# FFN gate rows staged in SBUF and stored per chunk, with the modulation buffers laid out anew

A Trainium2 kernel in raw Bass, reviewed for correctness before it was run.

## The reference

~~~python
import numpy as np
import jax
import jax.numpy as jnp
def _softmax(x, axis=-1):
    return jax.nn.softmax(x, axis=axis)
def _gelu(x):
    return jax.nn.gelu(x, approximate=True)
def _silu(x):
    return jax.nn.silu(x)
def _sigmoid(x):
    return jax.nn.sigmoid(x)
def _layernorm(x, axis=-1, eps=1e-05):
    m = jnp.mean(x, axis=axis, keepdims=True)
    v = jnp.var(x, axis=axis, keepdims=True)
    return (x - m) / jnp.sqrt(v + eps)
def _scatter_add(tgt, idx, src, axis=0):
    return tgt.at[idx].add(src)
def _segment_sum(src, seg, n):
    return jax.ops.segment_sum(src, seg, n)
kernel_name = 'mk_adaln_d1_jaxref_r4_ee8f5a'
def setup_inputs(seed: int=0):
    np.random.seed(seed)
    _w = jnp.asarray
    def _L0_attn_setup():
        import jax, jax.numpy as jnp
        import numpy as np
        DIM = 256
        HEADS = 16
        HEAD_DIM = DIM // HEADS
        SCALE = float(HEAD_DIM ** (-0.25))
        ROPE_BASE = 10000.0
        def apply_rope(x):
            B, N, H, D = x.shape
            half = D // 2
            inv_freq = 1.0 / ROPE_BASE ** (jnp.arange(half, dtype=jnp.float32) / half)
            freqs = jnp.arange(N, dtype=jnp.float32)[:, None] * inv_freq[None, :]
            cos = jnp.cos(freqs)[None, :, None, :].astype(x.dtype)
            sin = jnp.sin(freqs)[None, :, None, :].astype(x.dtype)
            x1, x2 = (x[..., :half], x[..., half:])
            return jnp.concatenate([x1 * cos - x2 * sin, x1 * sin + x2 * cos], axis=-1)
        key = jax.random.key(seed)
        k1, k2, k3 = jax.random.split(key, 3)
        x = jax.random.normal(k1, (4, 1024, DIM), dtype=jnp.float32)
        w_qkv = jax.random.normal(k2, (DIM, 3 * DIM), dtype=jnp.float32) * 0.02
        w_out = jax.random.normal(k3, (DIM, DIM), dtype=jnp.float32) * 0.02
        return {'x': x, 'w_qkv': w_qkv, 'w_out': w_out}
    _L0_attn_in = _L0_attn_setup()
    def _L0_ffn_setup():
        import jax, jax.numpy as jnp
        import numpy as np
        B, S, D, H, E = (2, 512, 256, 1024, 8)
        key = jax.random.key(seed)
        k0, k1, k2, k3 = jax.random.split(key, 4)
        x = jax.random.normal(k0, (B, S, D), dtype=jnp.float32)
        router_w = jax.random.normal(k1, (E, D), dtype=jnp.float32) * 0.02
        w1 = jax.random.normal(k2, (E, D, H), dtype=jnp.float32) * 0.02
        w2 = jax.random.normal(k3, (E, H, D), dtype=jnp.float32) * 0.02
        return {'x': x, 'router_w': router_w, 'w1': w1, 'w2': w2}
    _L0_ffn_in = _L0_ffn_setup()
    _L0_c = _w((lambda *s: np.random.randn(*s).astype(np.float32) * 0.05)(8, 256))
    _L0_wmod = _w((lambda *s: np.random.randn(*s).astype(np.float32) * 0.05)(256, 6 * 256) * 256 ** (-0.5))
    _d = {'L0_attn_x': _L0_attn_in['x'], 'L0_attn_w_qkv': _L0_attn_in['w_qkv'], 'L0_attn_w_out': _L0_attn_in['w_out'], 'L0_ffn_router_w': _L0_ffn_in['router_w'], 'L0_ffn_w1': _L0_ffn_in['w1'], 'L0_ffn_w2': _L0_ffn_in['w2'], 'L0_c': _L0_c, 'L0_wmod': _L0_wmod}
    _x0 = _d['L0_attn_x']
    _d['L0_attn_x'] = jax.random.normal(jax.random.fold_in(jax.random.key(seed), 1), (8, 512, 256), dtype=_x0.dtype)
    del _x0
    return _d
def reference(L0_attn_x, L0_attn_w_qkv, L0_attn_w_out, L0_ffn_router_w, L0_ffn_w1, L0_ffn_w2, L0_c, L0_wmod):
    def _L0_attn_ref(x, w_qkv, w_out):
        import jax, jax.numpy as jnp
        import numpy as np
        DIM = 256
        HEADS = 16
        HEAD_DIM = DIM // HEADS
        SCALE = float(HEAD_DIM ** (-0.25))
        ROPE_BASE = 10000.0
        def apply_rope(x):
            B, N, H, D = x.shape
            half = D // 2
            inv_freq = 1.0 / ROPE_BASE ** (jnp.arange(half, dtype=jnp.float32) / half)
            freqs = jnp.arange(N, dtype=jnp.float32)[:, None] * inv_freq[None, :]
            cos = jnp.cos(freqs)[None, :, None, :].astype(x.dtype)
            sin = jnp.sin(freqs)[None, :, None, :].astype(x.dtype)
            x1, x2 = (x[..., :half], x[..., half:])
            return jnp.concatenate([x1 * cos - x2 * sin, x1 * sin + x2 * cos], axis=-1)
        B, N, D = x.shape
        qkv = x @ w_qkv
        q, k, v = jnp.split(qkv, 3, axis=-1)
        q = q.reshape(B, N, HEADS, HEAD_DIM)
        k = k.reshape(B, N, HEADS, HEAD_DIM)
        v = v.reshape(B, N, HEADS, HEAD_DIM)
        q = apply_rope(q)
        k = apply_rope(k)
        q = jax.nn.elu(q * SCALE) + 1.0
        k = jax.nn.elu(k * SCALE) + 1.0
        qT = jnp.moveaxis(q, 1, 0)
        kT = jnp.moveaxis(k, 1, 0)
        vT = jnp.moveaxis(v, 1, 0)
        kv0 = jnp.zeros((B, HEADS, HEAD_DIM, HEAD_DIM), dtype=q.dtype)
        ks0 = jnp.zeros((B, HEADS, HEAD_DIM), dtype=q.dtype)
        def step(carry, qkv_t):
            kv, ks = carry
            qt, kt, vt = qkv_t
            kv = kv + jnp.einsum('bhd,bhm->bhdm', kt, vt)
            ks = ks + kt
            denom = jnp.maximum(jnp.einsum('bhd,bhd->bh', qt, ks), 1e-06)
            out_t = jnp.einsum('bhd,bhdm->bhm', qt, kv) / denom[..., None]
            return ((kv, ks), out_t)
        _, outT = jax.lax.scan(step, (kv0, ks0), (qT, kT, vT))
        out = jnp.moveaxis(outT, 0, 1).reshape(B, N, D)
        return out @ w_out
    def _L0_ffn_ref(x, router_w, w1, w2):
        import jax, jax.numpy as jnp
        import numpy as np
        B, S, D, H, E = (2, 512, 256, 1024, 8)
        b, s, d = x.shape
        e = router_w.shape[0]
        xf = x.reshape(-1, d)
        probs = jax.nn.softmax(xf @ router_w.T, axis=-1)
        topv, topi = jax.lax.top_k(probs, 2)
        topv = topv / (topv.sum(axis=-1, keepdims=True) + 1e-09)
        cw = (jax.nn.one_hot(topi, e, dtype=xf.dtype) * topv[..., None]).sum(axis=1)
        h = jax.nn.gelu(jnp.einsum('td,edh->teh', xf, w1), approximate=False)
        y = jnp.einsum('teh,ehd->ted', h, w2)
        out = jnp.einsum('te,ted->td', cw, y)
        return out.reshape(b, s, d)
    x = L0_attn_x
    mod = (_silu(L0_c) @ L0_wmod).reshape(L0_c.shape[0], 6, 1, -1)
    sa, ca, ga, sb, cb, gb = (mod[:, 0], mod[:, 1], mod[:, 2], mod[:, 3], mod[:, 4], mod[:, 5])
    ga = (2 * (ga >= 0) - 1) * jnp.maximum(jnp.abs(ga), 0.25)
    gb = (2 * (gb >= 0) - 1) * jnp.maximum(jnp.abs(gb), 0.25)
    h = _layernorm(x, axis=-1) * (1 + ca) + sa
    x = x + ga * _L0_attn_ref(h, L0_attn_w_qkv, L0_attn_w_out)
    h = _layernorm(x, axis=-1) * (1 + cb) + sb
    x = x + gb * _L0_ffn_ref(h, L0_ffn_router_w, L0_ffn_w1, L0_ffn_w2)
    return x
_drawn_inputs = setup_inputs
def setup_inputs(seed=0):
    import zlib
    import numpy as np
    out = dict(_drawn_inputs(seed))
    spreads = {}
    factors = {'L0_attn_w_qkv': 8.0,
     'L0_attn_w_out': 8.0,
     'L0_ffn_router_w': 3.299,
     'L0_ffn_w1': 2.946,
     'L0_ffn_w2': 2.867,
     'L0_c': 2.839,
     'L0_wmod': 2.832}
    for name, (base, spread) in spreads.items():
        noise = np.random.default_rng([zlib.crc32(name.encode()), seed]).standard_normal(out[name].shape)
        drawn = base * np.exp(spread * noise) if base else spread * noise
        out[name] = jnp.asarray(drawn.astype(out[name].dtype))
    for name, factor in factors.items():
        out[name] = (out[name] * factor).astype(out[name].dtype)
    return out
~~~

## The kernel before

This version passed the check below.

Parts that the change does not touch are left out, as marked.

~~~python
from contextlib import ExitStack
import numpy as np
import concourse.bass as bass
from concourse import mybir
ALU = mybir.AluOpType
ACT = mybir.ActivationFunctionType
AX_X = mybir.AxisListType.X
F32 = mybir.dt.float32
F16 = mybir.dt.float16
BF16 = mybir.dt.bfloat16
I32 = mybir.dt.int32
U32 = mybir.dt.uint32
P = 128
B, S, D = 8, 512, 256
NH, HD = 16, 16
E, H = 8, 1024
KT = D // P
MT = H // P
CPB = S // P
NC = B * CPB
T = B * S
VW = HD + 1
HG = 8
EW = KT * H
PIECE = 2 * EW // CPB
CUT = PIECE // 2
MAXB = (2 * T + E * (P - 1)) // P
UC = 8
TB = -(-MAXB // UC) * UC
LN_EPS = 1e-5
MASKED = -1e30
DEN_MIN = 1e-6
TOP_EPS = 1e-9
GATE_MIN = 0.25
WS = 64.0
Q_SCALE = float(HD ** -0.25)
ORDER_PE = (("aT", 4), ("ear", 3), ("sc1", 3), ("pj", 4), ("hT", 0), ("h2T", 6), ("pv0", 3), ("Tk", 2), ("pv1", 3),
            ("v", 0), ("state", 2), ("Tq", 2), ("lg", 6), ("sc0", 2), ("qk", 0))
ORDER_DVE = (("st", 0), ("st2", 5), ("mv", 0), ("mv2", 5), ("ve", 0), ("stl", 3), ("f", 2), ("nb", 0), ("sl0", 3),
             ("alo", 4), ("rope", 1), ("t1", 4), ("sl1", 3), ("hlo", 0), ("wlo", 2), ("den", 3), ("rec", 3),
             ("vlo", 0), ("at", 3))
ORDER_POOL = (("rs", 0), ("xm", 0), ("h", 0), ("slo", 2), ("R", 1), ("xm2", 5), ("x1", 4), ("h2", 5))
ORDER_ACT = (("exp", 2), ("sh0", 3), ("xn", 0), ("ahi", 4), ("shi", 2), ("sh1", 3), ("xn2", 5), ("hhi", 0),
             ("whi", 1), ("kTs", 2), ("h2Te", 6), ("vhi", 0), ("sth", 2), ("qTs", 2), ("lge", 6))
ORDER_SP = (("ldx", 0), ("ld", 2), ("ro", 6), ("so", 5), ("moda", 1), ("modg", 5), ("modb", 6), ("gb", 3))
NORM2 = 5
BOTH_NORMS = ("ve", "rs", "nb")
LAG_C = 2
NOWHERE = 2 * T
GB = 8
AHEAD = 5
class At:
    def __init__(self, b, c, unroll):
        self.unroll, self.b, self.c = unroll, b + c // unroll, c % unroll
        self.n = self.b * unroll + self.c
        self.p = self.c % 2
        self.pairs = self.b * (unroll // 2) + self.c // 2
    def slot(self, count):
        return self.c % count, self.b * (self.unroll // count) + self.c // count
    def back(self, k):
        return At(self.b, self.c - k, self.unroll)
    def inside(self, count):
        return not isinstance(self.n, int) or 0 <= self.n < count
def wait(eng, sem, value, most=None):
    if isinstance(value, int):
        if most is not None:
            value = min(value, most)
        if value <= 0:
            return
    eng.wait_ge(sem, value)
def adaln_block(nc, x, w_qkv, w_out, router_w, w1, w2, c_in, wmod, rope_cos, rope_sin, out):
    ctx = ExitStack()
    with ctx:
        def sb(name, shape, dt=F32):
            return ctx.enter_context(nc.sbuf_tensor(name, shape, dt))
        def sem(name):
            return ctx.enter_context(nc.semaphore(name))
        bank = [ctx.enter_context(nc.psum_tensor(f"bank{i}", [P, 512], F32)) for i in range(3)]
        hidden = [ctx.enter_context(nc.psum_tensor(f"hidden{g}", [P, 2, 512], F32)) for g in range(2)]
        bank += [hidden[g][:, i, :] for g in range(2) for i in range(2)]
        bank.append(ctx.enter_context(nc.psum_tensor("bank7", [P, 512], F32)))
        mod_d = nc.dram_tensor("mod_rows", (B, 6 * D), F32, kind="Internal").ap()
        rows_d = nc.dram_tensor("ffn_rows", (T, 2 * D), F32, kind="Internal").ap()
        w1s = [[[sb(f"w1{part}_k{k}_{g}", [P, E * CUT], F16) for g in range(2)] for k in range(KT)]
               for part in ("hi", "lo")]
        w2s = [sb(f"w2_{j}", [P, E * 2 * CUT], F16) for j in range(MT // 2)]
        stage = sb("stage", [P, 2, PIECE])
        ident = sb("ident", [P, P])
        ident16 = sb("ident16", [P, P], F16)
        ident_b = sb("ident_b", [P, P], BF16)
        later = sb("later", [P, P], BF16)
        before = sb("before", [P, P], F16)
        ones = sb("ones", [P, P], F16)
        minus_half = sb("minus_half", [P, 2])
        cos_t = sb("cos_t", [P, CPB, HD // 2])
        sin_t = sb("sin_t", [P, CPB, 2, HD // 2])
        wqhi = sb("wqhi", [P, KT, 3 * D], F16)
        wqlo = sb("wqlo", [P, KT, 3 * D], F16)
        wohi = sb("wohi", [P, KT, D], F16)
        wolo = sb("wolo", [P, KT, D], F16)
        rw32 = sb("rw32", [P, KT, E])
        am = sb("am", [P, 2, 2, 4 * P])
        am_flat = am[:, :, :, :].rearrange("p g o n -> p (g o n)")
        mod_a, mod_b = (am_flat[:, i * 4 * D:(i + 1) * 4 * D] for i in range(2))
        mod_g = sb("mod_g", [P, 2 * D])
        logits = sb("logits", [P, E, NC])
        xt = sb("xt", [P, 2 * CPB * D])
        st = sb("st", [P, 2, 6])
        mv = sb("mv", [P, 2, 2])
        var = sb("var", [P, 2])
        rstd = sb("rstd", [P, 2])
        nb = sb("nb", [P, 2])
        h = sb("h", [P, D])
        hT = sb("hT", [P, 2, 2, D], F16)
        ra = sb("ra", [P, 2 * D])
        rb = sb("rb", [P, 2 * D])
        feat = sb("feat", [P, 2 * D])
        v16 = sb("v16", [P, CPB, 2, NH, VW], F16)
        qst = sb("qst", [P, NH, 4, HD], F16)
        kst = sb("kst", [P, NH, 4, HD], F16)
        qstT = sb("qstT", [P, 8 * P], F16)
        kstT = sb("kstT", [P, 8 * P], F16)
        amhi = sb("amhi", [P, 2, 2, 4 * P], F16)
        amlo = sb("amlo", [P, 2, 2, 4 * P], F16)
        state = sb("state", [P, 2, 2, NH * VW], F16)
        den = sb("den", [P, NH])
        attn = sb("attn", [P, D])
        aT = sb("aT", [P, 2, D], F16)
        x1 = sb("x1", [P, 2, D])
# ... lines 130 to 153 left out
        yw = x1
        b_place = am_flat[:, 0:2 * 4 * P].rearrange(
            "p (w k i t) -> p w k i t", w=2, k=2, i=2)
        b_block = amhi[:, :, :, :].rearrange("p g o n -> p (g o n)").bitcast(F32)[:, 0:2 * 4 * TB].rearrange(
# ... lines 158 to 162 left out
            half = t.shape[1] // 2
            return t[:, half:2 * half].bitcast(F32)[0:rows, lo:lo + n]
        wmod_raw = [[late(w2s[(k * 3 + j) // 4], (k * 3 + j) % 4 * 512, 512) for j in range(3)] for k in range(KT)]
        wq_raw = [late(w2s[1], 1024, 3 * D), late(w2s[2], 0, 3 * D)]
        wo_raw = late(w2s[2], 768, KT * D).rearrange("p (k n) -> p k n", k=KT)
        rw_raw = late(w2s[2], 1280, D, E)
        c_raw = late(w2s[2], 1536, D, B)
        c_exp = late(w2s[2], 1792, KT * B).rearrange("p (k b) -> p k b", k=KT)
        mod_s = (late(w2s[3], 0, 4 * D, B), late(w1s[1][0][0], 0, 2 * D, B))
        iota_i = late(w2s[3], 1152, P).bitcast(I32)
        tile_i = late(w2s[3], 1280, NC).bitcast(I32)
        cT = late(w2s[3], 1312, KT * B).rearrange("p (k b) -> p k b", k=KT)
        gate_s = late(w1s[1][0][0], 512, 2 * D, B).rearrange("p (q n) -> p q n", q=2)
        gate_a = late(w1s[1][0][1], 0, 2 * D, B).rearrange("p (q n) -> p q n", q=2)
        def counters(prefix, names):
            return {k: sem(prefix + k) for k in names.split()}
        a_ = counters("a_", "st mv ve rs nb xn xm h hT hhi hlo v vhi vlo qk rope R exp f shi slo Tq qTs Tk kTs"
                            " state sth stl ear sc0 sh0 sl0 sc1 sh1 sl1 pv0 pv1 den rec at aT ahi alo pj"
                            " t1 x1 st2 mv2 xn2 xm2 h2 h2T h2Te lg lge whi wlo")
        s_x = [sem(f"s_x{c}") for c in range(CPB)]
        s_moda = sem("s_moda")
        s_modb = sem("s_modb")
        s_modg = sem("s_modg")
        s_gb = sem("s_gb")
        s_w = [sem("s_w0"), sem("s_w1")]
        s_out = [sem("s_out0"), sem("s_out1")]
        s_row = [sem("s_row0"), sem("s_row1")]
        s_ld = {k: sem("s_ld_" + k) for k in ("c", "wmod0", "wmod", "wq", "wo", "rw", "cos", "sin")}
        s_pool = sem("s_pool")
        s_dve = sem("s_dve")
        s_pe = sem("s_pe")
        s_act = sem("s_act")
        s_ms = sem("s_ms")
        b_ = counters("b_", "block place rhs mm")
        s_carry = sem("s_carry")
        c_ = counters("c_", "gi xh xl xT xTe hA hB lA lB sA sB gA gB glA glB y yl ys yw")
        s_g = [sem(f"s_g{q}") for q in range(GB)]
        s_sc = sem("s_sc")
        x_rows = x.rearrange("b s d -> (b s) d")
        out_rows = out.rearrange("b s d -> (b s) d")
        w1_v = w1.rearrange("e (k p) h -> p e k h", p=P)
        w2_v = w2.rearrange("e (m p) d -> p e m d", p=P)
        MOD = {k: i * D for i, k in enumerate(("sa", "ca", "ga", "sb", "cb", "gb"))}
        def x_slot(a):
            return xt[:, bass.ds((a.b % 2) * (CPB * D) + a.c * D, D)]
        def own(t, u):
            return t.rearrange("p (j u w) -> p j u w", u=2, w=VW)[64 * u:64 * u + 64, :, u, :]
        def steps_of(order, works):
            def step(a):
                for name, lag in order:
                    m = a.back(lag)
                    if m.inside(NC + NORM2 if name in BOTH_NORMS else NC):
                        works[name](m)
            return step
        def steps_a(eng, step, order, after=None, when=0):
            for c in range(2 * CPB):
                step(At(0, c, CPB))
                if c == when and after:
                    after()
            with eng.Fori(2, B - 1) as b:
# ... lines 223 to 242 left out
        class Chain:
            def __init__(self, eng, sem_):
                self.eng, self.sem, self.n = eng, sem_, 0
            def __call__(self, ins):
                self.n += 1
                ins.then_inc(self.sem, 1)
                self.eng.wait_ge(self.sem, self.n)
        def piece(a, part, half):
            if a.c < KT:
                return w1s[part][a.c][half][:, bass.ds(a.b * CUT, CUT)].rearrange("p (m n) -> p m n", m=2)
            return w2s[2 * (a.c - KT) + half][:, bass.ds(a.b * 2 * CUT, 2 * CUT)].rearrange(
                "p (m q n) -> p m q n", m=2, q=2)[:, :, part, :]
        def staged(a, half):
# ... lines 256 to 262 left out
        marks = {}
        def carry(eng):
            eng.sem_inc(s_carry, 1)
        POOL_CONST = 18
        POOL_IDENT = 2
        ACT_EXP, ACT_W, ACT_EXP2 = 1, 4, 5
        MOD_BANK = (1, 5, 6)
        PE_C, PE_MOD_A, PE_MOD, PE_RANK, PE_TABLE = 1, 2, 3, 4, 5
        @block.vector
        def _(dve):
# ... lines 273 to 281 left out
            for k, add in (("sa", 0.0), ("ca", 1.0)):
                o = MOD[k]
                link(v.tensor_scalar(mod_s[0][:, o:o + D], bank[MOD_BANK[0]][0:B, o:o + D], add, None, ALU.add))
            marks["mod_a"] = link.n
            dve.wait_ge(s_pool, POOL_CONST)
            def weights_of_attention():
# ... lines 288 to 293 left out
            def rest_of_modulation():
# ... lines 295 to 302 left out
                link(v.tensor_scalar(gate_s, gates, 0.0, -1e30, ALU.is_lt, ALU.mult))
                for q, k in enumerate(("ga", "gb")):
                    o = MOD[k]
                    link(v.scalar_tensor_tensor(out=mod_s[o // (4 * D)][:, o % (4 * D):o % (4 * D) + D],
                                                in0=gate_s[:, q, :], scalar=GATE_MIN, in1=gate_a[:, q, :],
                                                op0=ALU.add, op1=ALU.max))
                for q, (k, add) in enumerate((("sb", 0.0), ("cb", 1.0))):
                    o = MOD[k]
                    link(v.tensor_scalar(mod_s[o // (4 * D)][:, o % (4 * D):o % (4 * D) + D], rows[:, 1 + q, :],
                                         add, None, ALU.add))
# ... lines 313 to 315 left out
            def mean_var(m, k, ready, done):
                wait(dve, a_[ready], m.n + 1)
                carry(dve)
                v.bn_aggr(mv[:, k, :], st[:, k, :]).then_inc(a_[done], 1)
            def steadied(m):
# ... lines 321 to 333 left out
            def h_rest(m):
                wait(dve, a_["hhi"], m.n + 1)
                v.tensor_tensor(hT[:, m.p, 1, :], bank[0][:, 0:D], hT[:, m.p, 0, :], ALU.subtract)\
                    .then_inc(a_["hlo"], 1)
                if isinstance(m.n, int) and m.n == 0:
                    weights_of_attention()
            def v_low(m):
# ... lines 341 to 345 left out
            def rope(m):
                wait(dve, a_["qk"], m.n + 1)
                if isinstance(m.n, int) and m.n == 0:
                    dve.wait_ge(s_ld["cos"], 16)
                    dve.wait_ge(s_ld["sin"], 16)
# ... lines 351 to 490 left out
            link(v.tensor_tensor(fits, nblk_c.rearrange("p (u e) -> p u e", u=1).broadcast_to([P, TB, E]),
                                 iota_f[:, 0:TB].rearrange("p (j u) -> p j u", u=1).broadcast_to([P, TB, E]),
                                 ALU.is_le))
            link(v.tensor_reduce(cwT[:, :], fits, AX_X, ALU.add))
# ... lines 495 to 501 left out
            G = TB // UC
# ... lines 503 to 508 left out
            def two_chunks(a):
                def slots_of(u, n):
                    return slot_f[:, u, :, bass.ds(2 * a.n, 2)].rearrange("p k (i u) -> p k i u", u=1)\
                        .broadcast_to([P, 2, 2, n])
                def numbers(n):
                    return iota_f[:, 0:n].rearrange("p (k i t) -> p k i t", k=1, i=1).broadcast_to([P, 2, 2, n])
                wait(dve, b_["rhs"], a.n - 1)
                v.tensor_tensor(b_block[:, a.p, :, :, :], numbers(TB), slots_of(0, TB), ALU.is_equal)\
# ... lines 517 to 529 left out
            def load_gi(m):
                q, used = m.slot(GB)
                wait(dve, s_g[q], 16 * used)
                v.tensor_copy(gi[:, q:q + 1], gidx[:, bass.ds(m.n, 1)]).then_inc(c_["gi"], 1)
            for c in range(AHEAD):
                load_gi(At(0, c, UC))
# ... lines 536 to 543 left out
            def step_c(a):
                m = a.back(2)
                if m.inside(MAXB):
                    wait(dve, c_["yl"], m.n + 1)
                    v.tensor_tensor(y_sum, bank[1 + m.p][:, 0:D], y_low, ALU.add).then_inc(c_["ys"], 1)
                    wait(dve, s_sc, 16 * (m.n - 1))
                    q = m.c % GB
                    v.tensor_copy(si[:, q:q + 1], sidx[:, bass.ds(m.n, 1)])
                if a.back(-AHEAD).inside(MAXB):
                    load_gi(a.back(-AHEAD))
                if m.inside(MAXB):
                    wait(dve, c_["ys"], m.n + 1)
                    v.scalar_tensor_tensor(out=yw[:, m.p, :], in0=y_sum, scalar=cwT[:, bass.ds(m.n, 1)],
                                           in1=xg[q][:, D:2 * D], op0=ALU.mult, op1=ALU.mult)\
                        .then_inc(c_["yw"], 1)
                m = a.back(-1)
                if m.inside(MAXB):
                    wait(dve, c_["xT"], m.n + 1)
                    wait(dve, c_["hB"], m.n - 1)
                    v.tensor_copy(x16[:, m.p, :], bank[7 * m.p][:, 0:D].bitcast(F16)).then_inc(c_["xTe"], 1)
                if a.back(-2).inside(MAXB):
                    row_low(a.back(-2))
                if a.inside(MAXB):
                    for g, ready, done in ((0, "lA", "sA"), (1, "lB", "sB")):
                        wait(dve, c_[ready], a.n + 1)
# ... lines 569 to 579 left out
        def _(pool):
# ... lines 581 to 618 left out
            def modulated(m, dst, rows, part, op, ready, loaded, done):
                wait(pool, a_[ready], m.n + 1)
                if m.c == 0 and loaded is not None:
                    wait(pool, loaded, 16 * (m.b + 1))
                carry(pool)
                g.tensor_tensor(dst, dst, rows[:, bass.ds((m.b % 2) * 2 * D + part * D, D)], op).then_inc(a_[done], 1)
            def stack_low(m):
                wait(pool, a_["shi"], m.n + 1)
                f = feat[:, :].rearrange("p (q h u d) -> p q h u d", q=2, h=NH, u=1)
                g.tensor_tensor(qst[:, :, 1:4:2, :], f[:, 0].broadcast_to([P, NH, 2, HD]), qst[:, :, 0:3:2, :],
                                ALU.subtract)
                g.tensor_tensor(kst[:, :, 2:4, :], f[:, 1].broadcast_to([P, NH, 2, HD]), kst[:, :, 0:2, :],
                                ALU.subtract).then_inc(a_["slo"], 1)
            def residual(m):
                wait(pool, a_["t1"], m.n + 1)
                carry(pool)
                g.tensor_tensor(x1[:, m.p, :], x1[:, m.p, :], x_slot(m), ALU.add).then_inc(a_["x1"], 1)
            def rotated(m):
                wait(pool, a_["rope"], m.n + 1)
                g.tensor_tensor(ra[:, :], ra[:, :], rb[:, :], ALU.add).then_inc(a_["R"], 1)
            steps_a(pool, steps_of(ORDER_POOL, {
                "rs": root,
                "xm": lambda m: modulated(m, h[:, :], mod_a, 1, ALU.mult, "xn", s_moda, "xm"),
                "h": lambda m: modulated(m, h[:, :], mod_a, 0, ALU.add, "xm", None, "h"),
                "xm2": lambda m: modulated(m, h2[:, m.p, :], mod_b, 1, ALU.mult, "xn2", s_modb, "xm2"),
                "h2": lambda m: modulated(m, h2[:, m.p, :], mod_b, 0, ALU.add, "xm2", None, "h2"),
                "slo": stack_low, "x1": residual, "R": rotated}), ORDER_POOL)
            pool.wait_ge(s_dve, marks["block_e"])
            def two_chunks(a):
                i = bass.ds(2 * a.n, 2)
                wait(pool, b_["block"], a.n + 1)
                wait(pool, b_["mm"], a.n - 1)
                for q, val in enumerate((id1[:, i].rearrange("p (k i) -> p k i", k=1).broadcast_to([P, 2, 2]),
                                         small[:, 5:7, i])):
                    last = g.tensor_tensor(b_rhs[:, a.p, :, :, q, :], b_block[:, a.p, :, :, :],
                                           val.rearrange("p k (i u) -> p k i u", u=1).broadcast_to([P, 2, 2, TB]),
                                           ALU.mult)
                last.then_inc(b_["rhs"], 1)
            steps_b(pool, two_chunks)
            pool.wait_ge(s_row[0], 16 * (NC // 2))
            pool.wait_ge(s_row[1], 16 * (NC // 2))
            pool.wait_ge(s_gb, 16 * B)
            pool.wait_ge(s_out[0], 16 * (NC // 2))
            pool.wait_ge(s_out[1], 16 * (NC // 2))
            def gather(m):
                wait(pool, c_["gi"], m.n + 1)
                wait(pool, c_["yw"], m.n - GB + 1)
                carry(pool)
                q = m.c % GB
                g.indirect_dma_start(xg[q], None, rows_d,
                                     bass.IndirectOffsetOnAxis(ap=gi[:, q:q + 1], axis=0)).then_inc(s_g[q], 16)
            for c in range(AHEAD):
                gather(At(0, c, UC))
            def step_c(a):
                m = a.back(-AHEAD)
                if m.inside(MAXB):
                    gather(m)
                m = a.back(2)
                if m.inside(MAXB):
                    wait(pool, c_["yw"], m.n + 1)
                    wait(pool, s_sc, 16 * m.n)
                    carry(pool)
                    g.indirect_dma_start(out_rows, bass.IndirectOffsetOnAxis(ap=si[:, m.c % GB:m.c % GB + 1], axis=0),
                                         yw[:, m.p, :], None, bounds_check=T - 1, oob_is_err=False,
                                         compute_op=ALU.add).then_inc(s_sc, 16)
            steps_c(pool, step_c)
            pool.wait_ge(s_sc, 16 * MAXB)
        @block.scalar
        def _(act):
# ... lines 688 to 691 left out
            v.activation(c_exp, bank[0][:, 0:KT * B].rearrange("p (k b) -> p k b", k=KT), ACT.Exp, scale=-1.0)\
                .then_inc(s_act, 1)
            act.wait_ge(s_dve, marks["mod_a"])
            v.dma_start(mod_d[:, 0:2 * D], mod_s[0][:, 0:2 * D]).then_inc(s_ms, 16)
            act.wait_ge(s_ms, 16)
            v.dma_start(mod_a[:, 0:2 * D], mod_d[0:1, 0:2 * D].broadcast_to([P, 2 * D])).then_inc(s_moda, 16)
            act.wait_ge(s_pool, POOL_CONST)
            def weights_of_attention():
# ... lines 700 to 704 left out
            def normalised(m, k, dst, src, ready, done):
                wait(act, a_["nb"], ready)
                carry(act)
                v.activation(dst, src, ACT.Identity, bias=nb[:, k:k + 1], scale=rstd[:, k:k + 1])\
                    .then_inc(a_[done], 1)
# ... lines 710 to 716 left out
            def earlier_done(m):
                prev = m.back(1)
                if prev.inside(NC) and prev.c > 0:
                    wait(act, a_["ear"], (CPB - 1) * prev.b + prev.c)
            def h_high(m):
# ... lines 722 to 724 left out
                copy(hT[:, m.p, 0, :], bank[0][:, 0:D]).then_inc(a_["hhi"], 1)
                if isinstance(m.n, int) and m.n == 0:
                    weights_of_attention()
            def v_high(m):
# ... lines 729 to 737 left out
            def stack_high(m):
                wait(act, a_["f"], m.n + 1)
                wait(act, a_["Tq"], m.n)
                wait(act, a_["Tk"], m.n)
                prev = m.back(1)
                if prev.inside(NC) and prev.c < CPB - 1:
                    wait(act, a_["state"], (CPB - 1) * prev.b + prev.c + 1)
                f = feat[:, :].rearrange("p (q h u d) -> p q h u d", q=2, h=NH, u=1)
                copy(qst[:, :, 0:3:2, :], f[:, 0].broadcast_to([P, NH, 2, HD]))
                copy(kst[:, :, 0:2, :], f[:, 1].broadcast_to([P, NH, 2, HD])).then_inc(a_["shi"], 1)
            def q_copy(m):
                wait(act, a_["Tq"], m.n + 1)
# ... lines 750 to 775 left out
            def logits_out(m):
                wait(act, a_["lg"], m.n + 1)
                copy(logits[:, :, bass.ds(m.n, 1)], lg_ps.rearrange("p (e u) -> p e u", u=1)).then_inc(a_["lge"], 1)
            def weights_high(m):
                wait(act, s_w[m.p], 16 * (m.pairs + 1))
                copy(piece(m, 0, 0), staged(m, 0), WS)
                copy(piece(m, 0, 1), staged(m, 1), WS).then_inc(a_["whi"], 1)
            steps_a(act, steps_of(ORDER_ACT, {
                "xn": first_normalised, "hhi": h_high, "vhi": v_high, "exp": relu_exp, "shi": stack_high,
                "qTs": q_copy, "kTs": k_copy, "sh0": lambda m: scores_high(m, 0), "sh1": lambda m: scores_high(m, 1),
                "sth": state_high, "ahi": attention_high, "xn2": second_normalised, "h2Te": h2_copy,
                "lge": logits_out, "whi": weights_high}), ORDER_ACT)
# ... lines 788 to 797 left out
            def step_c(a):
                m = a.back(2)
                if m.inside(MAXB):
                    wait(act, c_["y"], m.n + 1)
                    wait(act, c_["yw"], m.n)
                    copy(y_low, bank[1 + m.p][:, D:2 * D]).then_inc(c_["yl"], 1)
                if a.back(-2).inside(MAXB):
                    row_high(a.back(-2))
                if a.inside(MAXB):
                    for g, ready, freed, done in ((0, "hA", "sA", "lA"), (1, "hB", "sB", "lB")):
                        wait(act, c_[ready], a.n + 1)
# ... lines 809 to 819 left out
        def _(pe):
# ... lines 821 to 919 left out
            def v_product(m):
                wait(pe, a_["hlo"], m.n + 1)
                if isinstance(m.n, int) and m.n == 0:
                    pe.wait_ge(s_dve, marks["wo"])
                bank_free(m, ("t1", -4), ("vlo", -1))
# ... lines 925 to 970 left out
            steps_a(pe, steps_of(ORDER_PE, {
                "hT": h_transpose, "v": v_product, "qk": qk_product, "Tq": q_transpose, "Tk": k_transpose,
                "state": state_product, "sc0": lambda m: scores(m, 0), "sc1": lambda m: scores(m, 1),
                "ear": earlier, "pv0": lambda m: attend(m, 0), "pv1": lambda m: attend(m, 1),
                "aT": a_transpose, "pj": projection, "h2T": h2_transpose, "lg": router}), ORDER_PE, rest_of_modulation)
            flat = stage[:, :, :].rearrange("p q n -> p (q n)")
# ... lines 977 to 980 left out
            def two_chunks(a):
                wait(pe, b_["place"], a.n + 1)
                wait(pe, b_["rhs"], a.n + 1)
                for j in range(4):
                    k, i = j // 2, j % 2
                    last = t.matmul(bank[7][:, 0:2 * TB], b_place[:, a.p, k, i, :],
                                    b_rhs[:, a.p, k, i, :, :].rearrange("p q j -> p (q j)"),
                                    start=(isinstance(a.n, int) and a.n == j == 0),
                                    stop=(isinstance(a.n, int) and a.n == NC // 2 - 1 and j == 3))
                last.then_inc(b_["mm"], 1)
            steps_b(pe, two_chunks)
# ... lines 992 to 1002 left out
            def step_c(a):
                if a.c == 0 and a.inside(MAXB):
                    digits = pe.value_load(block_e[0:1, bass.ds(a.b, 1)], min_val=0, max_val=E ** (UC + 1) - 1)
                    for c in (*range(UC), -1):
                        expert[c] = digits % E
                        digits = digits // E
                if a.back(-1).inside(MAXB):
                    xT(a.back(-1))
                if a.inside(MAXB):
                    e = expert[a.c]
                    wait(pe, c_["xTe"], a.n + 1)
                    for mt in range(MT):
# ... lines 1015 to 1018 left out
                        for k in range(KT):
                            w_ = bass.ds(e * CUT + q * P, P)
                            both = x16[:, a.p, :].rearrange("p (q n) -> p q n", q=2)[:, :, k * P:(k + 1) * P]
                            t.matmul(dst.rearrange("p (q n) -> p q n", q=2), w1s[0][k][g][:, w_], both,
# ... lines 1023 to 1025 left out
                        if q == 3:
                            last.then_inc(c_["hA" if g == 0 else "hB"], 1)
                m = a.back(1)
                if m.inside(MAXB):
                    e = expert[a.c - 1]
                    y = bank[1 + m.p]
                    wait(pe, c_["yw"], m.n - 1)
                    for mt in range(MT):
                        if mt % 4 == 0:
                            wait(pe, c_["glA" if mt == 0 else "glB"], m.n + 1)
                        w_ = e * 2 * CUT + mt % 2 * 2 * D
                        c_m = slice(mt * P, (mt + 1) * P)
                        t.matmul(y[:, :], ghi[:, m.p, c_m], w2s[mt // 2][:, bass.ds(w_, 2 * D)],
                                 start=(mt == 0), stop=False)
                        last = t.matmul(y[:, D:2 * D], glo[:, m.p, c_m], w2s[mt // 2][:, bass.ds(w_, D)],
                                        start=False, stop=(mt == MT - 1))
                    last.then_inc(c_["y"], 1)
            steps_c(pe, step_c)
        @block.sync
        def _(sp):
            def load_x(a):
                wait(sp, a_["x1"], a.n - 2 * CPB + 1)
                if isinstance(a.n, int):
                    wait(sp, a_["st"], a.n - CPB + 1)
                carry(sp)
                sp.dma_start(x_slot(a), x_rows[bass.ds(a.n * P, P), :]).then_inc(s_x[a.c], 16)
            def load_mod(dst, b, lo, n, done):
                sp.dma_start(dst[:, bass.ds((b % 2) * n * D, n * D)], mod_d[bass.ds(b, 1), lo * D:(lo + n) * D]
                             .broadcast_to([P, n * D])).then_inc(done, 16)
            def next_mod(m, used, dst, lo, n, done):
                if m.c == 0 and m.back(-CPB).inside(NC):
                    wait(sp, a_[used], m.n + 1)
                    carry(sp)
                    load_mod(dst, m.b + 1, lo, n, done)
            def load_piece(a):
                wait(sp, a_["wlo"], a.n - 1)
                if a.c < KT:
                    src = w1_v[:, bass.ds(a.b, 1), a.c, :].rearrange("p e h -> p (e h)")
                    dst = stage[:, a.p, :]
                else:
                    q = MT // 2
                    src = w2_v[:, bass.ds(a.b, 1), (a.c - KT) * q:(a.c - KT + 1) * q, :].rearrange(
                        "p e m d -> p (e m) d")
                    dst = stage[:, a.p, :].rearrange("p (m d) -> p m d", m=q)
                carry(sp)
                sp.dma_start(dst, src).then_inc(s_w[a.p], 16)
            def load_wmod(j, done):
                for k in range(KT):
                    sp.dma_start(wmod_raw[k][j], wmod[k * P:(k + 1) * P, 512 * j:512 * j + 512]).then_inc(done, 16)
            sp.dma_start(c_raw, c_in).then_inc(s_ld["c"], 16)
            load_wmod(0, s_ld["wmod0"])
            load_x(At(0, 0, CPB))
            for k in range(KT):
                sp.dma_start(wq_raw[k], w_qkv[k * P:(k + 1) * P, :]).then_inc(s_ld["wq"], 16)
            load_x(At(0, 1, CPB))
            sp.dma_start(wo_raw, w_out.rearrange("(k p) n -> p k n", p=P)).then_inc(s_ld["wo"], 16)
            sp.dma_start(cos_t[:, :, :], rope_cos).then_inc(s_ld["cos"], 16)
            sp.dma_start(sin_t[:, :, :, :], rope_sin).then_inc(s_ld["sin"], 16)
            sp.dma_start(rw_raw, router_w).then_inc(s_ld["rw"], 16)
            load_wmod(1, s_ld["wmod"])
            load_wmod(2, s_ld["wmod"])
            load_x(At(0, 2, CPB))
            load_x(At(0, 3, CPB))
            load_piece(At(0, 0, CPB))
            load_piece(At(0, 1, CPB))
            def rest_of_modulation():
                sp.wait_ge(s_dve, marks["mod"])
                sp.dma_start(mod_d[:, 2 * D:4 * D], mod_s[0][:, 2 * D:4 * D]).then_inc(s_ms, 16)
                sp.dma_start(mod_d[:, 4 * D:6 * D], mod_s[1]).then_inc(s_ms, 16)
                sp.wait_ge(s_ms, 48)
                load_mod(mod_g, 0, 2, 1, s_modg)
                load_mod(mod_b, 0, 3, 2, s_modb)
            def gate_rows(m):
                if m.c == 1:
                    b = bass.ds(m.b, 1)
                    carry(sp)
                    sp.dma_start(rows_d.rearrange("(b s) n -> b s n", b=B)[b, :, D:2 * D],
                                 mod_d[b, MOD["gb"]:MOD["gb"] + D].rearrange("b (u d) -> b u d", u=1)
                                 .broadcast_to([1, S, D])).then_inc(s_gb, 16)
            def store_out(m):
                wait(sp, a_["x1"], m.n + 1)
                carry(sp)
                sp.dma_start(out_rows[bass.ds(m.n * P, P), :], x1[:, m.p, :]).then_inc(s_out[m.p], 16)
            def store_row(m):
                wait(sp, a_["h2"], m.n + 1)
                carry(sp)
                sp.dma_start(rows_d[bass.ds(m.n * P, P), 0:D], h2[:, m.p, :]).then_inc(s_row[m.p], 16)
            def early(m, count):
                return isinstance(m.n, int) and m.n < count
            steps_a(sp, steps_of(ORDER_SP, {
                "ldx": lambda m: None if early(m, CPB) else load_x(m), "ld": lambda m: None if early(m, 2) else load_piece(m),
                "so": store_out, "ro": store_row, "moda": lambda m: next_mod(m, "xm", mod_a, 0, 2, s_moda),
                "modg": lambda m: next_mod(m, "t1", mod_g, 2, 1, s_modg),
                "modb": lambda m: next_mod(m, "xm2", mod_b, 3, 2, s_modb), "gb": gate_rows}),
                    ORDER_SP, rest_of_modulation, 1)
_INS = ["L0_attn_x", "L0_attn_w_qkv", "L0_attn_w_out", "L0_ffn_router_w", "L0_ffn_w1", "L0_ffn_w2",
        "L0_c", "L0_wmod"]
def rope_tables():
    hd2 = HD // 2
    inv = (np.float32(1.0) / np.float32(10000.0) ** (np.arange(hd2, dtype=np.float32) / np.float32(hd2)))
    ang = np.arange(S, dtype=np.float32)[:, None] * inv.astype(np.float32)[None, :]
    scale = np.float32(Q_SCALE / WS)
    cos, sin = np.cos(ang) * scale, np.sin(ang) * scale
    by_place = lambda t: np.ascontiguousarray(
        t.reshape((CPB, P) + t.shape[1:]).swapaxes(0, 1), dtype=np.float32)
    return by_place(cos), by_place(np.stack([-sin, sin], axis=1))
def kernel(**inputs):
    import concourse.bacc as _bacc
    from concourse.bass_utils import run_bass_kernel_spmd as _run
    nc = _bacc.Bacc("TRN2", target_bir_lowering=False, num_devices=1)
    arrays = {f"in_{name}_dram": np.ascontiguousarray(inputs[name]) for name in _INS}
    arrays["rope_cos"], arrays["rope_sin"] = rope_tables()
    args = [nc.dram_tensor(name, a.shape, mybir.dt.from_np(a.dtype), kind="ExternalInput").ap()
            for name, a in arrays.items()]
    args.append(nc.dram_tensor("out_dram", (B, S, D), F32, kind="ExternalOutput").ap())
    adaln_block(nc, *args)
    r = _run(nc, [arrays], core_ids=[0])
    return r.results[0]["out_dram"]
~~~

## The change

The second gate's row must stand beside every normalised token row in `rows_d`, so that the expert phase gathers both at once. Instead of one DRAM-to-DRAM broadcast per batch, the gate is broadcast into a double-buffered SBUF tile `mod_gb`. Each 128-token chunk then stores its share with a 128-partition DMA beside the row store. `mod_g` and `mod_gb` take the upper half of `am`, `mod_b` gets a tensor of its own, and `next_gate_rows` prefetches the next batch's gate once the slot's earlier readers are done.

~~~diff
--- before.py
+++ after.py
@@ -41,9 +41,9 @@
              ("vlo", 0), ("at", 3))
 ORDER_POOL = (("rs", 0), ("xm", 0), ("h", 0), ("slo", 2), ("R", 1), ("xm2", 5), ("x1", 4), ("h2", 5))
 ORDER_ACT = (("exp", 2), ("sh0", 3), ("xn", 0), ("ahi", 4), ("shi", 2), ("sh1", 3), ("xn2", 5), ("hhi", 0),
              ("whi", 1), ("kTs", 2), ("h2Te", 6), ("vhi", 0), ("sth", 2), ("qTs", 2), ("lge", 6))
-ORDER_SP = (("ldx", 0), ("ld", 2), ("ro", 6), ("so", 5), ("moda", 1), ("modg", 5), ("modb", 6), ("gb", 3))
+ORDER_SP = (("ldx", 0), ("ld", 2), ("ro", 6), ("gb", 6), ("so", 5), ("moda", 1), ("modg", 5), ("modb", 6), ("modgb", 6))
 NORM2 = 5
 BOTH_NORMS = ("ve", "rs", "nb")
 LAG_C = 2
 NOWHERE = 2 * T
@@ -100,10 +100,11 @@
         wolo = sb("wolo", [P, KT, D], F16)
         rw32 = sb("rw32", [P, KT, E])
         am = sb("am", [P, 2, 2, 4 * P])
         am_flat = am[:, :, :, :].rearrange("p g o n -> p (g o n)")
-        mod_a, mod_b = (am_flat[:, i * 4 * D:(i + 1) * 4 * D] for i in range(2))
-        mod_g = sb("mod_g", [P, 2 * D])
+        mod_a = am_flat[:, 0:4 * D]
+        mod_g, mod_gb = am_flat[:, 4 * D:6 * D], am_flat[:, 6 * D:8 * D]
+        mod_b = sb("mod_b", [P, 4 * D])
         logits = sb("logits", [P, E, NC])
         xt = sb("xt", [P, 2 * CPB * D])
         st = sb("st", [P, 2, 6])
         mv = sb("mv", [P, 2, 2])
@@ -183,8 +184,9 @@
         s_moda = sem("s_moda")
         s_modb = sem("s_modb")
         s_modg = sem("s_modg")
         s_gb = sem("s_gb")
+        s_modgb = sem("s_modgb")
         s_w = [sem("s_w0"), sem("s_w1")]
         s_out = [sem("s_out0"), sem("s_out1")]
         s_row = [sem("s_row0"), sem("s_row1")]
         s_ld = {k: sem("s_ld_" + k) for k in ("c", "wmod0", "wmod", "wq", "wo", "rw", "cos", "sin")}
@@ -656,9 +658,9 @@
                 last.then_inc(b_["rhs"], 1)
             steps_b(pool, two_chunks)
             pool.wait_ge(s_row[0], 16 * (NC // 2))
             pool.wait_ge(s_row[1], 16 * (NC // 2))
-            pool.wait_ge(s_gb, 16 * B)
+            pool.wait_ge(s_gb, 16 * NC)
             pool.wait_ge(s_out[0], 16 * (NC // 2))
             pool.wait_ge(s_out[1], 16 * (NC // 2))
             def gather(m):
                 wait(pool, c_["gi"], m.n + 1)
@@ -1056,8 +1058,13 @@
                 if m.c == 0 and m.back(-CPB).inside(NC):
                     wait(sp, a_[used], m.n + 1)
                     carry(sp)
                     load_mod(dst, m.b + 1, lo, n, done)
+            def next_gate_rows(m):
+                if m.c == 0 and m.back(-CPB).inside(NC):
+                    wait(sp, s_gb, 16 * CPB * m.b)
+                    carry(sp)
+                    load_mod(mod_gb, m.b + 1, 5, 1, s_modgb)
             def load_piece(a):
                 wait(sp, a_["wlo"], a.n - 1)
                 if a.c < KT:
                     src = w1_v[:, bass.ds(a.b, 1), a.c, :].rearrange("p e h -> p (e h)")
@@ -1094,15 +1101,15 @@
                 sp.dma_start(mod_d[:, 4 * D:6 * D], mod_s[1]).then_inc(s_ms, 16)
                 sp.wait_ge(s_ms, 48)
                 load_mod(mod_g, 0, 2, 1, s_modg)
                 load_mod(mod_b, 0, 3, 2, s_modb)
+                load_mod(mod_gb, 0, 5, 1, s_modgb)
             def gate_rows(m):
-                if m.c == 1:
-                    b = bass.ds(m.b, 1)
-                    carry(sp)
-                    sp.dma_start(rows_d.rearrange("(b s) n -> b s n", b=B)[b, :, D:2 * D],
-                                 mod_d[b, MOD["gb"]:MOD["gb"] + D].rearrange("b (u d) -> b u d", u=1)
-                                 .broadcast_to([1, S, D])).then_inc(s_gb, 16)
+                if m.c == 0:
+                    wait(sp, s_modgb, 16 * (m.b + 1))
+                carry(sp)
+                sp.dma_start(rows_d[bass.ds(m.n * P, P), D:2 * D], mod_gb[:, bass.ds((m.b % 2) * D, D)])\
+                    .then_inc(s_gb, 16)
             def store_out(m):
                 wait(sp, a_["x1"], m.n + 1)
                 carry(sp)
                 sp.dma_start(out_rows[bass.ds(m.n * P, P), :], x1[:, m.p, :]).then_inc(s_out[m.p], 16)
@@ -1115,9 +1122,9 @@
             steps_a(sp, steps_of(ORDER_SP, {
                 "ldx": lambda m: None if early(m, CPB) else load_x(m), "ld": lambda m: None if early(m, 2) else load_piece(m),
                 "so": store_out, "ro": store_row, "moda": lambda m: next_mod(m, "xm", mod_a, 0, 2, s_moda),
                 "modg": lambda m: next_mod(m, "t1", mod_g, 2, 1, s_modg),
-                "modb": lambda m: next_mod(m, "xm2", mod_b, 3, 2, s_modb), "gb": gate_rows}),
+                "modb": lambda m: next_mod(m, "xm2", mod_b, 3, 2, s_modb), "gb": gate_rows, "modgb": next_gate_rows}),
                     ORDER_SP, rest_of_modulation, 1)
 _INS = ["L0_attn_x", "L0_attn_w_qkv", "L0_attn_w_out", "L0_ffn_router_w", "L0_ffn_w1", "L0_ffn_w2",
         "L0_c", "L0_wmod"]
 def rope_tables():
~~~

## The check

The check is the build for the chip, then a run in the instruction-level simulator with its race detector on. The run must end, and the outputs must be finite and agree with the reference within bounds. The ways it can end:

A. it passes
B. a data race: two accesses to the same memory (SBUF, PSUM or DRAM) that nothing orders, a PSUM bank conflict among them
C. a semaphore race: a wait that different increments can meet, or an increment or clear that is not ordered with a wait and can change what the wait sees
D. deadlock or hang: instructions wait on each other for ever, whether the build finds the cycle, the simulator stops, or the run times out
E. NaN or inf turns up in an output or on the way
F. wrong values: finite, but they differ from the reference by more than the check allows
G. a read of memory that was never written or still holds another tile's data, or an access out of bounds
H. the build refuses the kernel: no space, an operand or instruction that the hardware rules do not allow, or a check of the builder such as low-precision accumulation
I. the chip stops the program with an error

## The review, before the run

**`mod_gb` slot reuse (least trusted).** The writer is `load_mod(mod_gb, m.b + 1, 5, 1, s_modgb)` into slot `(m.b + 1) % 2`. That slot's previous readers are the four gate-row DMAs of batch `m.b - 1`. The only wait for them is `wait(sp, s_gb, 16 * CPB * m.b)`.

- ORDER_SP puts `("gb", 6)` before `("modgb", 6)`. In the step that handles chunk (b,0), its gate-row DMA is therefore issued before the wait.
- For b=1, the first non-trivial case (loop trip b=2, c=2), the wait value is 64. Five DMAs, chunks 0 to 4, have been issued on `s_gb`, worth 80.
- Chunk 4's 16 increments can stand in for chunk 3's, so 64 can be reached with chunk 3 still reading the slot about to be overwritten. The same holds for b=2 to 6: 4b+1 DMAs issued against a wait for 4b.
- No other wait closes this. Nothing else on SP waits on `s_gb`, and the `s_modgb` wait in `gate_rows` concerns the load, not the earlier stores. `so` and `modb` wait on compute counters.
- Both DMAs being issued from SP does not help. The Trainium skill's DMA page says completion is not FIFO per issuing engine, and that two in-flight DMAs sharing a semaphore can satisfy a wait meant for the first.
- The rest of the kernel respects this: `s_x` per chunk, `s_w`, `s_out` and `s_row` per parity, `s_g` per slot, and `wmod0` apart from `wmod`. The old `s_gb` was waited on only for its full total.

In simulated time chunk 3's store has probably finished long before, so the values would be right. A detector that reasons about order should still object, either to the wait or to the DMA read against the DMA write.

**`s_modgb`.** Load b is the (b+1)th, and `wait(sp, s_modgb, 16 * (m.b + 1))` precedes the issue of load b+1 on SP. Only one load is in flight, so this is safe.

**Pool's final wait.** There are 32 gate-row DMAs, and `16 * NC` = 512 is the full total. Gathers read `rows_d` after it. Safe.

**Trip counts.** Gate rows run for n=0 to 31. Loads are the initial one plus m.b=0 to 6, eight in all. At n=28, `m.back(-CPB)` is 32 and is rejected. Safe.

**Deadlock.** The new `s_gb` and `s_modgb` waits on SP are only for DMAs it has already issued, and the first load is issued after step 1 while gate rows start at step 6. No cycle.

**Indices and values.** `lo=5, n=1` selects `5*D:6*D`, which is `MOD["gb"]`. Destination rows `n*P..n*P+127` all belong to batch `m.b`, since S is four chunks. The columns `D:2*D` do not meet the `0:D` of `store_row`. Safe.

**`am` layout.** `am_flat` has 2048 columns: `mod_a` 0:1024, `mod_g` 1024:1536, `mod_gb` 1536:2048. There is no overlap. `b_place` uses 0:1024, clear of the last gate-row DMAs. An alias of the upper half in the lines not shown is a residual risk if it is written before Pool's `s_gb` wait.

**Handles.** `mod_g` becomes an access pattern and `mod_b` a tensor. The visible uses slice with `[:, bass.ds(...)]`, which suits both.

**Space.** The change adds 2 KiB per partition. The visible tensors come to roughly 201 KiB before it, against about 208 KiB usable. `h2` and other hidden tensors take part of the rest, so it is tight but plausible. One extra semaphore leaves about 118, below the 256 on the core, of which some are reserved.

**Uninitialised reads and numerics.** Each slot is loaded before it is stored from, and the arithmetic is unchanged.

Chances: A 0.16, B 0.16, C 0.58, D 0.02, E 0.01, F 0.02, G 0.01, H 0.03, I 0.01.

Forecast: C

## The result

The version failed with a semaphore race.

~~~text
SemaphoreRace: SP (I-11631) waits for semaphore $164 s_gb >= 64, which can be met by SP (I-11504) (incremented it to 64) and also by SP (I-11603) (incremented it to 80): on hardware the wait may pass after either.
~~~

## The repair

A later version passed the same check. Against the failing version:

~~~diff
--- before.py
+++ after.py
@@ -36,19 +36,19 @@
 Q_SCALE = float(HD ** -0.25)
 ORDER_PE = (("aT", 4), ("ear", 3), ("sc1", 3), ("pj", 4), ("hT", 0), ("h2T", 6), ("pv0", 3), ("Tk", 2), ("pv1", 3),
             ("v", 0), ("state", 2), ("Tq", 2), ("lg", 6), ("sc0", 2), ("qk", 0))
 ORDER_DVE = (("st", 0), ("st2", 5), ("mv", 0), ("mv2", 5), ("ve", 0), ("stl", 3), ("f", 2), ("nb", 0), ("sl0", 3),
              ("alo", 4), ("rope", 1), ("t1", 4), ("sl1", 3), ("hlo", 0), ("wlo", 2), ("den", 3), ("rec", 3),
              ("vlo", 0), ("at", 3))
 ORDER_POOL = (("rs", 0), ("xm", 0), ("h", 0), ("slo", 2), ("R", 1), ("xm2", 5), ("x1", 4), ("h2", 5))
 ORDER_ACT = (("exp", 2), ("sh0", 3), ("xn", 0), ("ahi", 4), ("shi", 2), ("sh1", 3), ("xn2", 5), ("hhi", 0),
              ("whi", 1), ("kTs", 2), ("h2Te", 6), ("vhi", 0), ("sth", 2), ("qTs", 2), ("lge", 6))
-ORDER_SP = (("ldx", 0), ("ld", 2), ("ro", 6), ("gb", 6), ("so", 5), ("moda", 1), ("modg", 5), ("modb", 6), ("modgb", 6))
+ORDER_SP = (("ldx", 0), ("ld", 2), ("modgb", 6), ("ro", 6), ("gb", 6), ("so", 5), ("moda", 1), ("modg", 5), ("modb", 6))
 NORM2 = 5
 BOTH_NORMS = ("ve", "rs", "nb")
 LAG_C = 2
 NOWHERE = 2 * T
 GB = 8
 AHEAD = 5
 class At:
     def __init__(self, b, c, unroll):
         self.unroll, self.b, self.c = unroll, b + c // unroll, c % unroll
~~~

## Why

**The fault.** In the failing version `ORDER_SP` holds `("gb", 6)` before `("modgb", 6)`. Both have lag 6, so one step calls them for the same chunk `m`, gate row first. `gate_rows` issues a store that adds 16 to `s_gb`. `next_gate_rows` then runs `wait(sp, s_gb, 16 * CPB * m.b)`, meant to say that the stores of all earlier batches have landed.

**The arithmetic.** At chunk (b,0) the stores 0 to 4b have been issued, which is 4b+1 stores, but the wait asks only for the 64b that 4b stores give.

- At m.b=0 the value is 0, and `wait` returns without emitting anything.
- At m.b=1 the value is 64, the number in the message. Only m.b=1 gives it, so I-11631 is the wait at m.n=4. With lag 6 that is a.n=10, or b=2, c=2.
- The increments to 64 and 80 are the fourth and fifth, from the stores of chunks 3 and 4. The fifth was issued earlier in the same step as the wait.

Nothing on SP ties the landing of chunk 3's store to this wait. 64 can also be reached with part of chunk 4's increments in place of part of chunk 3's. The load behind the wait, `load_mod(mod_gb, m.b + 1, 5, 1, s_modgb)`, writes slot `(m.b + 1) % 2`, which is the slot that chunk 3's store reads. Counting goes wrong in the same way for m.b=2 to 6, but the tool names only the first case.

**The repair.** Its only hunk moves `("modgb", 6)` ahead of `("gb", 6)`. At chunk (b,0) the wait for 64b is now reached with exactly 4b stores issued. Only the full total meets it, and then every reader of the slot has finished. This cures the fault: the wait now means what the load needs, with no line of `next_gate_rows` changed. The moved wait is for stores that SP has already issued itself, so it adds no cycle. Passing over `ro`, `so`, `moda`, `modg` and `modb` plays no part in it. The buffer layout, `pool.wait_ge(s_gb, 16 * NC)` and the trip counts do not bear on the fault either.

**What stays open.** The move shifts a similar pattern to `s_modgb`. Load b+1 is now issued before `wait(sp, s_modgb, 16 * (m.b + 1))`, so loads b and b+1 have both been issued where that wait asks only for the count up to load b. The repaired version passed, and no output says why.

A likely reason is distance. The two loads are four steps apart. At a.n=4b+6, `load_piece` waits for `a_["wlo"]` >= 4b+3, so the piece loaded at a.n=4b+4, after load b, should already have been used. By the Trainium skill's page on DMA bandwidth and descriptors, a DMA engine's semaphore write lands after all that engine's earlier writes. A later piece spread over all 16 engines would then prove load b landed. This assumes that the detector follows that rule and that the `wlo` code, left out above, waits for its piece. Issuing the gate-row wait before the next load, with a `s_gb` wait still ahead of the first new store, would not need that argument (not run).

## On a chip

The wait is unsound on a chip as well: the Trainium skill's DMA page says that two DMAs in flight on one semaphore can meet a wait meant for the first. Actual harm looks unlikely, because chunk 3's store was issued one step earlier, and the same page says that within one engine's queue an earlier descriptor has finished reading when a later one completes, which would help to protect the slot if both that store and the load put each partition on the same engine. No chip run is shown.

## The review in hindsight

The review was right in letter and cause. The deciding step was to count stores issued against the wait in step order: "Five DMAs, chunks 0 to 4, have been issued on `s_gb`, worth 80" against a wait for 64. Those are the two numbers in the tool's message, at the trip that the review named.

It did not let same-queue issue from SP close the suspicion, and it looked for another wait that might close it before deciding. It also noticed that the older code waited on `s_gb` only for its full total, so the shared counter had been harmless before.

Its verdict on `s_modgb`, "Only one load is in flight, so this is safe", holds for the failing order, where the wait comes before the next load. It should not be carried over to the repaired order. No real flaw shows.

## What to carry to other kernels

When a semaphore that was waited on only for its final total gains a wait in the middle, count the DMAs already issued at that point in program order. If more have been issued than the wait counts, a later one can stand in for an earlier one, even from the same issuing engine, unless something else already proves the earlier ones complete. In a step driven by an order table, the place of an entry and its lag decide that count, so put the wait that frees a slot ahead of the next increment of its semaphore, or use one semaphore per slot and make the same count on it. After moving an entry, recount every other semaphore whose wait and increment changed places.
